# Pacing the indirect row gathers in the summing phase with filler work on the GpSimd queue

A Trainium2 kernel in raw Bass, reviewed for correctness before it was run.

## The reference

~~~python
import numpy as np
import jax
import jax.numpy as jnp
def _softmax(x, axis=-1):
    return jax.nn.softmax(x, axis=axis)
def _gelu(x):
    return jax.nn.gelu(x, approximate=True)
def _silu(x):
    return jax.nn.silu(x)
def _sigmoid(x):
    return jax.nn.sigmoid(x)
def _layernorm(x, axis=-1, eps=1e-05):
    m = jnp.mean(x, axis=axis, keepdims=True)
    v = jnp.var(x, axis=axis, keepdims=True)
    return (x - m) / jnp.sqrt(v + eps)
def _scatter_add(tgt, idx, src, axis=0):
    return tgt.at[idx].add(src)
def _segment_sum(src, seg, n):
    return jax.ops.segment_sum(src, seg, n)
kernel_name = 'mk_gnn_resnorm_d4_gnn_r8_2075d3'
def setup_inputs(seed: int=0):
    np.random.seed(seed)
    _w = jnp.asarray
    def _rec_inputs():
        import jax
        import jax.numpy as jnp
        _gk = jax.random.key(seed)
        x = -0.0005121 + 1.001 * jax.random.normal(jax.random.fold_in(_gk, 1), (12500, 32), jnp.float32)
        _s = jax.random.randint(jax.random.fold_in(_gk, 2), (100000,), 0, 12500, jnp.int32)
        _d = jax.random.randint(jax.random.fold_in(_gk, 3), (100000,), 0, 12500, jnp.int32)
        _loop = jnp.arange(12500, dtype=jnp.int32)
        src = jnp.concatenate([_s, _d, _loop])
        dst = jnp.concatenate([_d, _s, _loop])
        _o = jnp.argsort(dst, stable=True)
        src = src[_o]
        dst = dst[_o]
        edge_attr_32 = -0.00010739 + 0.99994 * jax.random.normal(jax.random.fold_in(_gk, 12), (212500, 32), jnp.float32)
        edge_weight = jax.random.uniform(jax.random.fold_in(_gk, 14), (212500,), jnp.float32, 0.0, 1)
        return (x, src, dst, edge_attr_32, edge_weight)
    x, src, dst, edge_attr_32, edge_weight = _rec_inputs()
    def _L0_gnn_setup():
        import jax, jax.numpy as jnp
        import numpy as np
        N_NODES = 12500
        N_EDGES = 200000
        F_IN = 32
        F_OUT = 32
        key = jax.random.key(seed)
        kx, kr, kc, kv, kw = jax.random.split(key, 5)
        x = jax.random.normal(kx, (N_NODES, F_IN), dtype=jnp.float32)
        rows = jnp.sort(jax.random.randint(kr, (N_EDGES,), 0, N_NODES, dtype=jnp.int64))
        cols = jax.random.randint(kc, (N_EDGES,), 0, N_NODES, dtype=jnp.int64)
        vals = jax.random.uniform(kv, (N_EDGES,), dtype=jnp.float32)
        weight = jax.random.normal(kw, (F_IN, F_OUT), dtype=jnp.float32) / np.sqrt(F_IN)
        return {'x': x, 'rows': rows, 'cols': cols, 'vals': vals, 'weight': weight}
    _L0_gnn_all = _L0_gnn_setup()
    _L0_gnn_in = {k: v for k, v in _L0_gnn_all.items() if k in ('weight',)}
    del _L0_gnn_all
    def _L1_gnn_setup():
        import jax, jax.numpy as jnp
        import numpy as np
        N_NODES = 6250
        N_EDGES = 100000
        C_IN = 32
        C_OUT = 32
        BN_EPS = 1e-05
        def batch_norm(h, gamma, beta):
            mean = jnp.mean(h, axis=0)
            var = jnp.mean((h - mean) ** 2, axis=0)
            return (h - mean) * jax.lax.rsqrt(var + BN_EPS) * gamma + beta
        key = jax.random.key(seed)
        ks = jax.random.split(key, 8)
        x = jax.random.normal(ks[0], (N_NODES, C_IN), dtype=jnp.float32)
        edge_index = jax.random.randint(ks[1], (2, N_EDGES), 0, N_NODES, dtype=jnp.int64)
        s1 = 1.0 / np.sqrt(2 * C_IN)
        s2 = 1.0 / np.sqrt(C_OUT)
        W1 = jax.random.uniform(ks[2], (2 * C_IN, C_OUT), jnp.float32, -s1, s1)
        b1 = jax.random.uniform(ks[3], (C_OUT,), jnp.float32, -s1, s1)
        W2 = jax.random.uniform(ks[4], (C_OUT, C_OUT), jnp.float32, -s2, s2)
        b2 = jax.random.uniform(ks[5], (C_OUT,), jnp.float32, -s2, s2)
        gamma1 = jnp.ones((C_OUT,), jnp.float32)
        beta1 = jnp.zeros((C_OUT,), jnp.float32)
        gamma2 = jnp.ones((C_OUT,), jnp.float32)
        beta2 = jnp.zeros((C_OUT,), jnp.float32)
        return {'x': x, 'W1': W1, 'b1': b1, 'gamma1': gamma1, 'beta1': beta1, 'W2': W2, 'b2': b2, 'gamma2': gamma2, 'beta2': beta2, 'edge_index': edge_index}
    _L1_gnn_all = _L1_gnn_setup()
    _L1_gnn_in = {k: v for k, v in _L1_gnn_all.items() if k in ('W1', 'b1', 'gamma1', 'beta1', 'W2', 'b2', 'gamma2', 'beta2')}
    del _L1_gnn_all
    def _L2_gnn_setup():
        import jax, jax.numpy as jnp
        import numpy as np
        N_NODES = 12500
        N_EDGES = 200000
        NUM_FEATURES = 32
        HIDDEN = 64
        def _gcn_conv(h, W, b, src, dst, norm, inv_deg, n_nodes):
            h = h @ W
            msg = h[src] * norm[:, None]
            agg = jax.ops.segment_sum(msg, dst, num_segments=n_nodes)
            agg = agg + h * inv_deg[:, None]
            return agg + b
        key = jax.random.key(seed)
        k_x, k_e, k_w1, k_b1, k_w2, k_b2 = jax.random.split(key, 6)
        X = jax.random.normal(k_x, (N_NODES, NUM_FEATURES), dtype=jnp.float32)
        connections = jax.random.randint(k_e, (2, N_EDGES), 0, N_NODES, dtype=jnp.int64)
        W1 = jax.random.normal(k_w1, (NUM_FEATURES, HIDDEN), dtype=jnp.float32) / np.sqrt(NUM_FEATURES)
        b1 = jnp.zeros((HIDDEN,), dtype=jnp.float32)
        W2 = jax.random.normal(k_w2, (HIDDEN, NUM_FEATURES), dtype=jnp.float32) / np.sqrt(HIDDEN)
        b2 = jnp.zeros((NUM_FEATURES,), dtype=jnp.float32)
        return {'X': X, 'connections': connections, 'W1': W1, 'b1': b1, 'W2': W2, 'b2': b2}
    _L2_gnn_all = _L2_gnn_setup()
    _L2_gnn_in = {k: v for k, v in _L2_gnn_all.items() if k in ('W1', 'b1', 'W2', 'b2')}
    del _L2_gnn_all
    def _L3_gnn_setup():
        import jax, jax.numpy as jnp
        import numpy as np
        N_NODES = 12500
        N_EDGES = 50000
        D = 32
        EH = 128
        STEPS = 6
        def _gru_cell(x, h, wih, whh, bih, bhh):
            gi = x @ wih.T + bih
            gh = h @ whh.T + bhh
            ir, iz, inn = jnp.split(gi, 3, axis=-1)
            hr, hz, hn = jnp.split(gh, 3, axis=-1)
            r = jax.nn.sigmoid(ir + hr)
            z = jax.nn.sigmoid(iz + hz)
            n = jnp.tanh(inn + r * hn)
            return (1.0 - z) * n + z * h
        key = jax.random.key(seed)
        ks = jax.random.split(key, 12)
        s = 0.05
        return {'n_feat': jax.random.normal(ks[0], (N_NODES, D), jnp.float32), 'e_feat': jax.random.normal(ks[1], (N_EDGES, D), jnp.float32), 'src': jax.random.randint(ks[2], (N_EDGES,), 0, N_NODES, jnp.int32), 'dst': jax.random.randint(ks[3], (N_EDGES,), 0, N_NODES, jnp.int32), 'lin0_w': jax.random.normal(ks[4], (D, D), jnp.float32) * s, 'lin0_b': jnp.zeros((D,), jnp.float32), 'en1_w': jax.random.normal(ks[5], (EH, D), jnp.float32) * s, 'en1_b': jnp.zeros((EH,), jnp.float32), 'en2_w': jax.random.normal(ks[6], (D * D, EH), jnp.float32) * s, 'en2_b': jnp.zeros((D * D,), jnp.float32), 'conv_bias': jnp.zeros((D,), jnp.float32), 'gru_wih': jax.random.normal(ks[7], (3 * D, D), jnp.float32) * s, 'gru_whh': jax.random.normal(ks[8], (3 * D, D), jnp.float32) * s, 'gru_bih': jnp.zeros((3 * D,), jnp.float32), 'gru_bhh': jnp.zeros((3 * D,), jnp.float32)}
    _L3_gnn_all = _L3_gnn_setup()
    _L3_gnn_in = {k: v for k, v in _L3_gnn_all.items() if k in ('lin0_w', 'lin0_b', 'en1_w', 'en1_b', 'en2_w', 'en2_b', 'conv_bias', 'gru_wih', 'gru_whh', 'gru_bih', 'gru_bhh')}
    del _L3_gnn_all
    return {'x': x, 'src': src, 'dst': dst, 'edge_attr_32': edge_attr_32, 'edge_weight': edge_weight, 'L0_gnn_weight': _L0_gnn_in['weight'], 'L1_gnn_W1': _L1_gnn_in['W1'], 'L1_gnn_b1': _L1_gnn_in['b1'], 'L1_gnn_gamma1': _L1_gnn_in['gamma1'], 'L1_gnn_beta1': _L1_gnn_in['beta1'], 'L1_gnn_W2': _L1_gnn_in['W2'], 'L1_gnn_b2': _L1_gnn_in['b2'], 'L1_gnn_gamma2': _L1_gnn_in['gamma2'], 'L1_gnn_beta2': _L1_gnn_in['beta2'], 'L2_gnn_W1': _L2_gnn_in['W1'], 'L2_gnn_b1': _L2_gnn_in['b1'], 'L2_gnn_W2': _L2_gnn_in['W2'], 'L2_gnn_b2': _L2_gnn_in['b2'], 'L3_gnn_lin0_w': _L3_gnn_in['lin0_w'], 'L3_gnn_lin0_b': _L3_gnn_in['lin0_b'], 'L3_gnn_en1_w': _L3_gnn_in['en1_w'], 'L3_gnn_en1_b': _L3_gnn_in['en1_b'], 'L3_gnn_en2_w': _L3_gnn_in['en2_w'], 'L3_gnn_en2_b': _L3_gnn_in['en2_b'], 'L3_gnn_conv_bias': _L3_gnn_in['conv_bias'], 'L3_gnn_gru_wih': _L3_gnn_in['gru_wih'], 'L3_gnn_gru_whh': _L3_gnn_in['gru_whh'], 'L3_gnn_gru_bih': _L3_gnn_in['gru_bih'], 'L3_gnn_gru_bhh': _L3_gnn_in['gru_bhh']}
def reference(x, src, dst, edge_attr_32, edge_weight, L0_gnn_weight, L1_gnn_W1, L1_gnn_b1, L1_gnn_gamma1, L1_gnn_beta1, L1_gnn_W2, L1_gnn_b2, L1_gnn_gamma2, L1_gnn_beta2, L2_gnn_W1, L2_gnn_b1, L2_gnn_W2, L2_gnn_b2, L3_gnn_lin0_w, L3_gnn_lin0_b, L3_gnn_en1_w, L3_gnn_en1_b, L3_gnn_en2_w, L3_gnn_en2_b, L3_gnn_conv_bias, L3_gnn_gru_wih, L3_gnn_gru_whh, L3_gnn_gru_bih, L3_gnn_gru_bhh):
    import jax
    import jax.numpy as jnp
    def _L0_gnn_ref(x, rows, cols, vals, weight):
        import jax, jax.numpy as jnp
        import numpy as np
        N_NODES = 12500
        N_EDGES = 200000
        F_IN = 32
        F_OUT = 32
        gathered = x[cols] * vals[:, None]
        z = jax.ops.segment_sum(gathered, rows, num_segments=x.shape[0])
        return z @ weight
    def _L1_gnn_ref(x, W1, b1, gamma1, beta1, W2, b2, gamma2, beta2, edge_index):
        import jax, jax.numpy as jnp
        import numpy as np
        N_NODES = 6250
        N_EDGES = 100000
        C_IN = 32
        C_OUT = 32
        BN_EPS = 1e-05
        def batch_norm(h, gamma, beta):
            mean = jnp.mean(h, axis=0)
            var = jnp.mean((h - mean) ** 2, axis=0)
            return (h - mean) * jax.lax.rsqrt(var + BN_EPS) * gamma + beta
        row, col = (edge_index[0], edge_index[1])
        ef = jnp.concatenate([x[row], x[col]], axis=-1)
        h = jax.nn.relu(batch_norm(ef @ W1 + b1, gamma1, beta1))
        h = jax.nn.relu(batch_norm(h @ W2 + b2, gamma2, beta2))
        out = jax.ops.segment_sum(h, row, num_segments=x.shape[0])
        return out
    def _L2_gnn_ref(X, connections, W1, b1, W2, b2):
        import jax, jax.numpy as jnp
        import numpy as np
        N_NODES = 12500
        N_EDGES = 200000
        NUM_FEATURES = 32
        HIDDEN = 64
        def _gcn_conv(h, W, b, src, dst, norm, inv_deg, n_nodes):
            h = h @ W
            msg = h[src] * norm[:, None]
            agg = jax.ops.segment_sum(msg, dst, num_segments=n_nodes)
            agg = agg + h * inv_deg[:, None]
            return agg + b
        n_nodes = X.shape[0]
        src, dst = (connections[0], connections[1])
        ones = jnp.ones(src.shape[0], dtype=X.dtype)
        deg = jax.ops.segment_sum(ones, dst, num_segments=n_nodes) + 1.0
        inv_sqrt = jax.lax.rsqrt(deg)
        norm = inv_sqrt[src] * inv_sqrt[dst]
        inv_deg = 1.0 / deg
        h = _gcn_conv(X, W1, b1, src, dst, norm, inv_deg, n_nodes)
        h = _gcn_conv(h, W2, b2, src, dst, norm, inv_deg, n_nodes)
        return jax.nn.relu(h)
    def _L3_gnn_ref(n_feat, e_feat, src, dst, lin0_w, lin0_b, en1_w, en1_b, en2_w, en2_b, conv_bias, gru_wih, gru_whh, gru_bih, gru_bhh):
        import jax, jax.numpy as jnp
        import numpy as np
        N_NODES = 12500
        N_EDGES = 50000
        D = 32
        EH = 128
        STEPS = 6
        def _gru_cell(x, h, wih, whh, bih, bhh):
            gi = x @ wih.T + bih
            gh = h @ whh.T + bhh
            ir, iz, inn = jnp.split(gi, 3, axis=-1)
            hr, hz, hn = jnp.split(gh, 3, axis=-1)
            r = jax.nn.sigmoid(ir + hr)
            z = jax.nn.sigmoid(iz + hz)
            n = jnp.tanh(inn + r * hn)
            return (1.0 - z) * n + z * h
        n_nodes = n_feat.shape[0]
        out = jax.nn.relu(n_feat @ lin0_w.T + lin0_b)
        h = out
        eh = jax.nn.relu(e_feat @ en1_w.T + en1_b)
        w_e = (eh @ en2_w.T + en2_b).reshape(-1, D, D)
        for _ in range(STEPS):
            msg = jnp.einsum('ei,eio->eo', out[src], w_e)
            agg = jax.ops.segment_sum(msg, dst, num_segments=n_nodes) + conv_bias
            m = jax.nn.relu(agg)
            h = _gru_cell(m, h, gru_wih, gru_whh, gru_bih, gru_bhh)
            out = h
        return out
    edge_index = jnp.stack([src, dst])
    x = _layernorm(x + _L0_gnn_ref(x, src, dst, edge_weight, L0_gnn_weight), axis=-1)
    x = _layernorm(x + _L1_gnn_ref(x, L1_gnn_W1, L1_gnn_b1, L1_gnn_gamma1, L1_gnn_beta1, L1_gnn_W2, L1_gnn_b2, L1_gnn_gamma2, L1_gnn_beta2, edge_index), axis=-1)
    x = _layernorm(x + _L2_gnn_ref(x, edge_index, L2_gnn_W1, L2_gnn_b1, L2_gnn_W2, L2_gnn_b2), axis=-1)
    x = _layernorm(x + _L3_gnn_ref(x, edge_attr_32, src, dst, L3_gnn_lin0_w, L3_gnn_lin0_b, L3_gnn_en1_w, L3_gnn_en1_b, L3_gnn_en2_w, L3_gnn_en2_b, L3_gnn_conv_bias, L3_gnn_gru_wih, L3_gnn_gru_whh, L3_gnn_gru_bih, L3_gnn_gru_bhh), axis=-1)
    return x
_drawn_inputs = setup_inputs
def setup_inputs(seed=0):
    import zlib
    import numpy as np
    out = dict(_drawn_inputs(seed))
    spreads = {'L1_gnn_gamma1': (1.0, 0.2),
     'L1_gnn_beta1': (0.0, 0.1),
     'L1_gnn_gamma2': (1.0, 0.2),
     'L1_gnn_beta2': (0.0, 0.1),
     'L2_gnn_b1': (0.0, 0.1),
     'L2_gnn_b2': (0.0, 0.1),
     'L3_gnn_lin0_b': (0.0, 0.1),
     'L3_gnn_en1_b': (0.0, 0.1),
     'L3_gnn_en2_b': (0.0, 0.1),
     'L3_gnn_conv_bias': (0.0, 0.1),
     'L3_gnn_gru_bih': (0.0, 0.1),
     'L3_gnn_gru_bhh': (0.0, 0.1)}
    factors = {}
    for name, (base, spread) in spreads.items():
        noise = np.random.default_rng([zlib.crc32(name.encode()), seed]).standard_normal(out[name].shape)
        drawn = base * np.exp(spread * noise) if base else spread * noise
        out[name] = jnp.asarray(drawn.astype(out[name].dtype))
    for name, factor in factors.items():
        out[name] = (out[name] * factor).astype(out[name].dtype)
    return out
~~~

## The kernel before

This version passed the check below.

Parts that the change does not touch are left out, as marked.

~~~python
from contextlib import ExitStack
import numpy as np
import concourse.bass as bass
from concourse import mybir
ALU = mybir.AluOpType
ACT = mybir.ActivationFunctionType
AX = mybir.AxisListType.X
F32 = mybir.dt.float32
BF16 = mybir.dt.bfloat16
I32 = mybir.dt.int32
P = 128
N = 12500
D = 32
E = 212500
NB = 100
LO = N // NB
CHUNK = 4096
CC = CHUNK // P
NCH = -(-E // CHUNK)
EP = NCH * CHUNK
COLS = EP // P
G = 16
NG = -(-((E + NB * (P - 1)) // P) // G)
NG += NG % 2
TILES = NG * G
SPARE = (EP - E + P - 1) // P
TT = TILES + SPARE
SR = 4
DR = 2 + D
EH = 128
HID = 64
STEPS = 6
EPS = 1e-5
PLACE = 32
W = NB * D
Q = NB // 4
GD = G * D
def build(nc, a, out):
    top = ExitStack()
    def dram(name, shape, dt=F32):
        return nc.dram_tensor(name, shape, dt).ap()
    class Phase(ExitStack):
        def __init__(self, tag):
            super().__init__()
            self.tag, self.sems = tag, []
        def sb(self, name, shape, dt=F32):
            return self.enter_context(nc.sbuf_tensor(f"{self.tag}_{name}", shape, dt))
        def ps(self, name, shape, dt=F32):
            return self.enter_context(nc.psum_tensor(f"{self.tag}_{name}", shape, dt))
        def sem(self, name):
            s = self.enter_context(nc.semaphore(f"{self.tag}_{name}"))
            self.sems.append(s)
            return s
        def end(self):
            with nc.Block() as block:
                @block.gpsimd
                def _(pool):
                    for s in self.sems:
                        pool.dma_reset(range(s.num, s.num + 1))
                        pool.sem_clear(s)
    src_bucket = dram("src_bucket", [EP], BF16)
    dst_bucket = dram("dst_bucket", [EP], BF16)
    src_lo = dram("src_lo", [EP])
    dst_lo = dram("dst_lo", [EP])
    by_src = dram("by_src", [P, TT, SR])
    by_dst = dram("by_dst", [P, TT, DR])
    dst_meta = dram("dst_meta", [P, TILES, 2])
    hid_t = dram("hid_t", [P, TILES * P])
    edge_h1 = dram("edge_h1", [P, TILES * D])
    edge_h2 = dram("edge_h2", [P, TILES * D])
    table = dram("table", [N + 1, D])
    wide_table = dram("wide_table", [N + 1, 2 * D])
    def nodes(t):
        return t[0:N, :].rearrange("(l b) f -> l b f", b=NB)
    with top:
        def sb(name, shape, dt=F32):
            return top.enter_context(nc.sbuf_tensor(name, shape, dt))
        ident = sb("ident", [P, P])
        ones = sb("ones", [P, P])
        ones_b = sb("ones_b", [P, 1], BF16)
        iota_lo = sb("iota_lo", [P, LO])
        iota_b16 = sb("iota_b16", [P, P], BF16)
        iota_p = sb("iota_p", [P, 1])
        before = sb("before", [P, P])
        same_f = sb("same_f", [P, P])
        eps_t = sb("eps_t", [P, 1])
        X = sb("X", [LO, W])
        ACC = sb("ACC", [LO, W])
        deg = sb("deg", [LO, NB])
        start_s = sb("start_s", [P, 1])
        start_d = sb("start_d", [P, 1])
        off_s = sb("off_s", [1, TILES], I32)
        off_d = sb("off_d", [1, TILES], I32)
        with Phase('const') as ph:
            ramp = ph.sb("ramp", [P, P])
            filled, made, done = ph.sem("filled"), ph.sem("made"), ph.sem("done")
            x_in = ph.sem("x_in")
            with nc.Block() as block:
                @block.sync
                def _(sp):
                    sp.dma_start(X[:, :], nodes(a["x"]).rearrange("l b f -> l (b f)")).then_inc(x_in, 16)
                    sp.dma_start(table[:, :], a["x"][:, :]).then_inc(x_in, 16)
                    sp.dma_start(wide_table[N:N + 1, :],
                                 a["zeros"][0:1, 0:2 * D]).then_inc(x_in, 16)
                    sp.wait_ge(x_in, 48)
                    sp.wait_ge(made, 4)
                    for i in range(4):
                        for j in range(4):
                            sp.dma_start(same_f[i * D:(i + 1) * D, j * D:(j + 1) * D],
                                         ident[0:D, 0:D]).then_inc(done, 16)
                    sp.wait_ge(done, 16 * 16)
                @block.gpsimd
                def _(pool):
                    pool.memset(ident[:, :], 0.0).then_inc(filled, 1)
                    pool.memset(before[:, :], 0.0).then_inc(filled, 1)
                    pool.wait_ge(filled, 2)
                    pool.affine_select(out=ident[:, :], in_=ident[:, :], compare_op=ALU.not_equal, fill=1.0,
                                       base=0, pattern=[[-1, P]], channel_multiplier=1).then_inc(made, 1)
                    pool.affine_select(out=before[:, :], in_=before[:, :], compare_op=ALU.is_ge, fill=1.0,
                                       base=0, pattern=[[-1, P]], channel_multiplier=1).then_inc(made, 1)
                    pool.iota(ramp[:, :], [[1, P]], base=0, channel_multiplier=0,
                              allow_small_or_imprecise_dtypes=True).then_inc(made, 1)
                    pool.iota(iota_p[:, :], [[0, 1]], base=0, channel_multiplier=1,
                              allow_small_or_imprecise_dtypes=True).then_inc(made, 1)
                @block.vector
                def _(dve):
                    dve.memset(ones[:, :], 1.0)
                    dve.memset(ones_b[:, :], 1.0)
                    dve.memset(eps_t[:, :], EPS)
                    dve.memset(ACC[:, :], 0.0)
                    dve.memset(deg[:, :], 0.0)
                    dve.wait_ge(made, 4)
                    dve.tensor_copy(iota_lo[:, :], ramp[:, 0:LO])
                    dve.tensor_copy(iota_b16[:, :], ramp[:, :])
                    dve.memset(before[:, NB:P], 0.0)
            ph.end()
        with Phase('keys') as ph:
            node = [ph.sb(f"node{k}", [P, COLS], I32) for k in range(2)]
            nf = ph.sb("nf", [P, COLS])
            qi = ph.sb("qi", [P, COLS], I32)
            fix = ph.sb("fix", [P, COLS])
            lo = [ph.sb(f"lo{k}", [P, COLS]) for k in range(2)]
            bucket = [ph.sb(f"bucket{k}", [P, COLS]) for k in range(2)]
            lo16 = [ph.sb(f"lo16{k}", [P, COLS], BF16) for k in range(2)]
            bucket16 = [ph.sb(f"bucket16{k}", [P, COLS], BF16) for k in range(2)]
            loaded, keyed, kept = ph.sem("loaded"), ph.sem("keyed"), ph.sem("kept")
            with nc.Block() as block:
                @block.sync
                def _(sp):
                    for k, name in enumerate(("src", "dst")):
                        sp.dma_start(node[k][:, :], a[name].rearrange("(p c) -> p c", p=P)).then_inc(loaded, 16)
                    for k, (bd, ld) in enumerate(((src_bucket, src_lo), (dst_bucket, dst_lo))):
                        sp.wait_ge(keyed, k + 1)
                        sp.dma_start(bd.rearrange("(p c) -> p c", p=P), bucket16[k][:, :]).then_inc(kept, 16)
                        sp.dma_start(ld.rearrange("(p c) -> p c", p=P), lo[k][:, :]).then_inc(kept, 16)
                    sp.wait_ge(kept, 64)
                @block.vector
                def _(dve):
                    dve.wait_ge(loaded, 32)
                    for k in range(2):
                        dve.tensor_copy(nf[:, :], node[k][:, :])
                        dve.drain()
                        dve.tensor_scalar(qi[:, :], nf[:, :], 1.0 / NB, None, ALU.mult)
                        dve.drain()
                        dve.tensor_copy(lo[k][:, :], qi[:, :])
                        dve.drain()
                        dve.scalar_tensor_tensor(out=bucket[k][:, :], in0=lo[k][:, :], scalar=-float(NB),
                                                 in1=nf[:, :], op0=ALU.mult, op1=ALU.add)
                        dve.drain()
                        dve.tensor_scalar(fix[:, :], bucket[k][:, :], 0.0, None, ALU.is_lt)
                        dve.drain()
                        dve.tensor_tensor(lo[k][:, :], lo[k][:, :], fix[:, :], ALU.subtract)
                        dve.drain()
                        dve.scalar_tensor_tensor(out=bucket[k][:, :], in0=fix[:, :], scalar=float(NB),
                                                 in1=bucket[k][:, :], op0=ALU.mult, op1=ALU.add)
                        dve.drain()
                        dve.tensor_scalar(fix[:, :], bucket[k][:, :], float(NB), None, ALU.is_ge)
                        dve.drain()
                        dve.tensor_tensor(lo[k][:, :], lo[k][:, :], fix[:, :], ALU.add)
                        dve.drain()
                        dve.scalar_tensor_tensor(out=bucket[k][:, :], in0=fix[:, :], scalar=-float(NB),
                                                 in1=bucket[k][:, :], op0=ALU.mult, op1=ALU.add)
                        dve.drain()
                        dve.tensor_scalar(fix[:, :], nf[:, :], float(N), float(NB), ALU.is_ge, ALU.mult)
                        dve.drain()
                        dve.tensor_tensor(bucket[k][:, :], bucket[k][:, :], fix[:, :], ALU.add)
                        dve.drain()
                        dve.tensor_copy(lo16[k][:, :], lo[k][:, :])
                        dve.drain()
                        dve.tensor_copy(bucket16[k][:, :], bucket[k][:, :]).then_inc(keyed, 1)
            ph.end()
            HG = 16
            HN = COLS // HG
# ... lines 194 to 254 left out
            RW = TILES // 4
# ... lines 256 to 299 left out
        def order(other, bucket_d, lo_d, recs, R, start):
            FILL = max(f for f in range(1, 64) if TT % f == 0)
            FILLS = TT // FILL
            K = NB + 1
            EARLY, PIECE = 8, 512
# ... lines 305 to 432 left out
        TMP = sb("TMP", [LO, W])
# ... lines 434 to 518 left out
                        dve.drain()
                        dve.tensor_tensor(f3(y), f3(y), per_bucket(m), ALU.subtract).then_inc(centred, 1)
                        dve.wait_ge(squared, 1)
                        dve.tensor_reduce(v[:, :], f3(sq), AX, ALU.add).then_inc(varied, 1)
                        dve.wait_ge(rooted, 1)
                        dve.reciprocal(v[:, :], v[:, :])
                        dve.drain()
                        dve.tensor_tensor(f3(to), f3(y), per_bucket(v), ALU.mult)
                    @block.scalar
                    def _(act):
                        act.wait_ge(centred, 1)
                        act.activation(sq[:, :], y[:, :], ACT.Square).then_inc(squared, 1)
                        act.wait_ge(varied, 1)
                        act.activation(v[:, :], v[:, :], ACT.Sqrt, bias=eps_t[0:LO, :],
                                       scale=1.0 / D).then_inc(rooted, 1)
                ph.end()
        def node_products(tag, source, rhs, take):
            with Phase(tag) as ph:
                turned = [ph.sb(f"turned{s}", [P, LO]) for s in range(2)]
                p_t = [ph.ps(f"p_t{s}", [P, 512]) for s in range(2)]
                p_o = [[ph.ps(f"p_o{s}{k}", [P, 512]) for k in range(len(rhs))] for s in range(2)]
                t_ok, c_ok, o_ok, taken = (ph.sem(n) for n in ("t_ok", "c_ok", "o_ok", "taken"))
                with nc.Block() as block:
                    @block.tensor
                    def _(pe):
                        def turn(q):
                            if q >= 2:
                                pe.wait_ge(c_ok, q - 1)
                            pe.transpose(p_t[q % 2][:, 0:LO], source[:, q * P:(q + 1) * P],
                                         ident[0:LO, 0:LO]).then_inc(t_ok, 1)
                        turn(0)
                        for q in range(Q):
                            if q + 1 < Q:
                                turn(q + 1)
                            pe.wait_ge(c_ok, q + 1)
                            if q >= 2:
                                pe.wait_ge(taken, q - 1)
                            for k, w in enumerate(rhs):
                                ins = pe.matmul(p_o[q % 2][k][0:LO, 0:P], turned[q % 2][:, :], w[:, :],
                                                start=True, stop=True)
                            ins.then_inc(o_ok, 1)
                    @block.scalar
                    def _(act):
                        for q in range(Q):
                            act.wait_ge(t_ok, q + 1)
                            if q >= 2:
                                act.wait_ge(o_ok, q - 1)
                            act.copy(turned[q % 2][:, :], p_t[q % 2][:, 0:LO]).then_inc(c_ok, 1)
                    @block.vector
                    def _(dve):
                        for q in range(Q):
                            dve.wait_ge(o_ok, q + 1)
                            take(dve, q, [p[0:LO, 0:P] for p in p_o[q % 2]]).then_inc(taken, 1)
                ph.end()
        def store_table(tag, parts):
            with Phase(tag) as ph:
                stored = ph.sem("stored")
                with nc.Block() as block:
                    @block.sync
                    def _(sp):
                        for to, of in parts:
                            sp.dma_start(to, of).then_inc(stored, 16)
                        sp.wait_ge(stored, 16 * len(parts))
                ph.end()
        def clear(t):
            with nc.Block() as block:
                @block.vector
                def _(dve):
                    dve.memset(t[:, :], 0.0)
        AHEAD = 2 * G
        def add_sums(dve, ph_added, summed, p_sum, off, acc, g, s, bufs=2):
            dve.load(add_regs, off[0:1, bass.ds(g * G, G)])
            dve.wait_ge(summed, g + (bufs + 1))
            for j in range(G):
                at = dve.snap(add_regs[j], min_val=0, max_val=W - D)
                to = acc[0:LO, bass.ds(at, D)]
                dve.wait_ge(ph_added, g * G + (j + bufs * G))
                dve.tensor_tensor(to, to, p_sum[s][0:LO, j * D:(j + 1) * D], ALU.add).then_inc(ph_added, 1)
        class EdgeNetwork:
            def __init__(self, ph):
                self.rec = [ph.sb(f"rec{s}", [P, G, DR]) for s in range(2)]
                self.head = [ph.sb(f"head{s}", [P, G, 2]) for s in range(2)]
                self.attr = [ph.sb(f"attr{s}", [P, GD]) for s in range(2)]
                self.attr_t = [ph.sb(f"attr_t{s}", [P, 4 * P]) for s in range(2)]
                self.hid = [ph.sb(f"hid{s}", [P, G * P]) for s in range(2)]
                self.p_t = [ph.ps(f"p_t{s}", [P, 512]) for s in range(2)]
                self.p_e = [ph.ps(f"p_e{n}", [P, 512]) for n in range(4)]
                self.rec_in = [ph.sem(f"rec_in{s}") for s in range(2)]
                self.kept = [ph.sem(f"kept{s}") for s in range(2)]
                self.parted, self.turned, self.copied, self.mapped, self.relued, self.fetched, self.storing = (
                    ph.sem(n) for n in ("parted", "turned", "copied", "mapped", "relued", "fetched", "storing"))
            def start_sp(self, sp):
                for s in range(2):
                    sp.sem_inc(self.kept[s], 32)
            def start_dve(self, dve):
                dve.sem_inc(self.parted, 2)
            def start_act(self, act):
                act.sem_inc(self.copied, 2)
                act.sem_inc(self.relued, 4)
                act.sem_inc(self.mapped, 8)
            def fetch(self, sp, i, s):
                g = i * 2 + s
                sp.wait_ge(self.parted, g + 1)
                sp.sem_inc(self.fetched, 1)
                sp.dma_start(self.rec[s][:, :, :], by_dst[:, bass.ds(g * G, G), :]).then_inc(self.rec_in[s], 16)
            def store(self, sp, i, s):
                g = i * 2 + s
                sp.wait_ge(self.relued, g * 4 + 8)
                sp.sem_inc(self.storing, 1)
                sp.dma_start(dst_meta[:, bass.ds(g * G, G), :], self.head[s][:, :, :]).then_inc(self.kept[s], 16)
                sp.dma_start(hid_t[:, bass.ds(g * (G * P), G * P)], self.hid[s][:, :]).then_inc(self.kept[s], 16)
            def end(self, sp):
                for s in range(2):
                    sp.wait_ge(self.kept[s], NG // 2 * 32 + 32)
            def part(self, dve, i, s):
                dve.wait_ge(self.rec_in[s], i * 16 + 16)
                dve.wait_ge(self.copied, i * 2 + (s + 1))
                dve.wait_ge(self.kept[s], i * 32 + 32)
                dve.tensor_copy(self.attr[s][:, :].rearrange("p (t f) -> p t f", f=D), self.rec[s][:, :, 2:DR])
                dve.tensor_copy(self.head[s][:, :, :], self.rec[s][:, :, 0:2]).then_inc(self.parted, 1)
            def turn(self, pe, i, s):
                g = i * 2 + s
                pe.wait_ge(self.parted, g + 3)
                pe.wait_ge(self.copied, g + 1)
                for k in range(4):
                    ins = pe.transpose(self.p_t[s][:, k * P:(k + 1) * P], self.attr[s][:, k * P:(k + 1) * P], ident[:, :])
                ins.then_inc(self.turned, 1)
            def times(self, pe, i, s):
                g = i * 2 + s
                pe.wait_ge(self.copied, g + 3)
                for n in range(4):
                    pe.wait_ge(self.relued, g * 4 + (n + 1))
                    pe.matmul(self.p_e[n][:, :], en1[n][:, :], self.attr_t[s][:, :],
                              start=True, stop=True).then_inc(self.mapped, 1)
            def copy(self, act, i, s):
                g = i * 2 + s
                act.wait_ge(self.turned, g + 1)
                act.wait_ge(self.mapped, g * 4 + 4)
                act.copy(self.attr_t[s][:, :], self.p_t[s][:, :]).then_inc(self.copied, 1)
            def relu(self, act, i, s):
                g = i * 2 + s
                to = self.hid[s][:, :].rearrange("p (k n e) -> p n k e", k=4, n=4)
                act.wait_ge(self.kept[s], i * 32 + 32)
                for n in range(4):
                    act.wait_ge(self.mapped, g * 4 + (n + 9))
                    act.activation(to[:, n, :, :], self.p_e[n][:, :].rearrange("p (k e) -> p k e", k=4), ACT.Relu,
                                   bias=en1b[:, :]).then_inc(self.relued, 1)
        NBUF = max(n for n in range(2, 6) if NG % n == 0)
        SUMW = -(-W // 512) * 512
        def sum_rows(tag, meta, tab, off, acc):
            with Phase(tag) as ph:
                mt = [ph.sb(f"mt{s}", [P, G, 2]) for s in range(NBUF)]
                xg = [ph.sb(f"xg{s}", [P, G, D]) for s in range(NBUF)]
                hit = [ph.sb(f"hit{s}", [P, G, LO]) for s in range(NBUF)]
                p_acc = ph.ps("p_acc", [P, SUMW])
                meta_in = [ph.sem(f"meta_in{s}") for s in range(NBUF)]
                rows_in = [ph.sem(f"rows_in{s}") for s in range(NBUF)]
                hits, summed, cleared, begun = (ph.sem(n) for n in ("hits", "summed", "cleared", "begun"))
                with nc.Block() as block:
                    @block.sync
                    def _(sp):
                        def fetch(i, s):
                            sp.dma_start(mt[s][:, :, :], meta[:, bass.ds((i * NBUF + s) * G, G), :]).then_inc(meta_in[s], 16)
                        for s in range(NBUF):
                            fetch(0, s)
                        with sp.Fori(0, NG // NBUF - 1) as i:
                            for s in range(NBUF):
                                sp.wait_ge(hits, i * NBUF + (s + 1))
                                sp.wait_ge(rows_in[s], i * (16 * G) + 16 * G)
                                sp.sem_inc(begun, 1)
                                fetch(i + 1, s)
                    @block.gpsimd
                    def _(pool):
                        with pool.Fori(0, NG // NBUF) as i:
                            for s in range(NBUF):
                                pool.wait_ge(meta_in[s], i * 16 + 16)
                                pool.wait_ge(summed, i * NBUF + (s + 1))
                                pool.sem_inc(begun, 1)
                                for j in range(G):
                                    pool.indirect_dma_start(
                                        xg[s][:, j, :], None, tab[:, :],
                                        bass.IndirectOffsetOnAxis(ap=mt[s][:, j, 0:1].bitcast(I32), axis=0)).then_inc(rows_in[s], 16)
                    @block.vector
                    def _(dve):
                        dve.memset(p_acc[:, :], 0.0).then_inc(cleared, 1)
                        with dve.Fori(0, NG // NBUF) as i:
                            for s in range(NBUF):
                                dve.wait_ge(meta_in[s], i * 16 + 16)
                                dve.wait_ge(summed, i * NBUF + (s + 1))
                                for j in range(G):
                                    ins = dve.tensor_scalar(hit[s][:, j, :], iota_lo[:, :], mt[s][:, j, 1:2], None,
                                                            ALU.is_equal)
                                ins.then_inc(hits, 1)
                        dve.wait_ge(summed, NG + NBUF)
                        dve.tensor_copy(acc[:, :], p_acc[0:LO, 0:W])
                    @block.tensor
                    def _(pe):
                        pe.sem_inc(summed, NBUF)
                        pe.wait_ge(cleared, 1)
                        with pe.Fori(0, NG // NBUF) as i:
                            for s in range(NBUF):
                                g = i * NBUF + s
                                pe.load(row_regs, off[0:1, bass.ds(g * G, G)])
                                pe.wait_ge(hits, g + 1)
                                pe.wait_ge(rows_in[s], i * (16 * G) + 16 * G)
                                for j in range(G):
                                    at = pe.snap(row_regs[j], min_val=0, max_val=W - D)
                                    ins = pe.matmul(p_acc[0:LO, bass.ds(at, D)], hit[s][:, j, :], xg[s][:, j, :],
                                                    start=False, stop=True, skip_group_check=True)
                                ins.then_inc(summed, 1)
                ph.end()
        def gather_sum(tag, meta, mr, tab, weighted, off, acc, edges=False):
            with Phase(tag) as ph:
                net = EdgeNetwork(ph) if edges else None
                mt = [ph.sb(f"mt{s}", [P, G, mr]) for s in range(2)]
                xg = [ph.sb(f"xg{s}", [P, G, D]) for s in range(2)]
                hit = [ph.sb(f"hit{s}", [P, G, LO]) for s in range(2)]
                p_sum = [ph.ps(f"p_sum{s}", [P, 512]) for s in range(2)]
                meta_in = [ph.sem(f"meta_in{s}") for s in range(2)]
                rows_in = [ph.sem(f"rows_in{s}") for s in range(2)]
                hits, summed, added, begun = (ph.sem(n) for n in ("hits", "summed", "added", "begun"))
                with nc.Block() as block:
                    @block.sync
                    def _(sp):
                        def fetch(i, s):
                            sp.wait_ge(summed, i * 2 + (s + 1))
                            sp.sem_inc(begun, 1)
                            sp.dma_start(mt[s][:, :, :], meta[:, bass.ds((i * 2 + s) * G, G), :]).then_inc(meta_in[s], 16)
                            if net:
                                net.fetch(sp, i, s)
                        def store(i, s):
                            if net:
                                net.store(sp, i, s)
                        if net:
                            net.start_sp(sp)
                        fetch(0, 0)
                        with sp.Fori(0, NG // 2 - 1) as i:
                            fetch(i, 1)
                            store(i, 0)
                            fetch(i + 1, 0)
                            store(i, 1)
                        fetch(NG // 2 - 1, 1)
                        store(NG // 2 - 1, 0)
                        store(NG // 2 - 1, 1)
                        if net:
                            net.end(sp)
                    if net:
                        @block.scalar
                        def _(act):
                            net.start_act(act)
                            with act.Fori(0, NG // 2) as i:
                                for s in range(2):
                                    net.copy(act, i, s)
                                    net.relu(act, i, s)
                    @block.gpsimd
                    def _(pool):
                        with pool.Fori(0, NG // 2) as i:
                            for s in range(2):
                                pool.wait_ge(meta_in[s], i * 16 + 16)
                                pool.wait_ge(summed, i * 2 + (s + 1))
                                pool.sem_inc(begun, 1)
                                for j in range(G):
                                    pool.indirect_dma_start(
                                        xg[s][:, j, :], None, tab[:, :],
                                        bass.IndirectOffsetOnAxis(ap=mt[s][:, j, 0:1].bitcast(I32), axis=0)).then_inc(rows_in[s], 16)
                    @block.vector
                    def _(dve):
                        def find(i, s):
                            dve.wait_ge(meta_in[s], i * 16 + 16)
                            dve.wait_ge(summed, i * 2 + (s + 1))
                            for j in range(G):
                                if weighted:
                                    ins = dve.tensor_scalar(hit[s][:, j, :], iota_lo[:, :], mt[s][:, j, 1:2],
                                                            mt[s][:, j, 2:3], ALU.is_equal, ALU.mult)
                                else:
                                    ins = dve.tensor_scalar(hit[s][:, j, :], iota_lo[:, :], mt[s][:, j, 1:2],
                                                            None, ALU.is_equal)
                            ins.then_inc(hits, 1)
                            if net:
                                net.part(dve, i, s)
                        if net:
                            net.start_dve(dve)
                        dve.sem_inc(added, AHEAD)
                        find(0, 0)
                        with dve.Fori(0, NG // 2 - 1) as i:
                            find(i, 1)
                            add_sums(dve, added, summed, p_sum, off, acc, i * 2, 0)
                            find(i + 1, 0)
                            add_sums(dve, added, summed, p_sum, off, acc, i * 2 + 1, 1)
                        find(NG // 2 - 1, 1)
                        add_sums(dve, added, summed, p_sum, off, acc, NG - 2, 0)
                        add_sums(dve, added, summed, p_sum, off, acc, NG - 1, 1)
                    @block.tensor
                    def _(pe):
                        pe.sem_inc(summed, 2)
                        with pe.Fori(0, NG // 2) as i:
                            for s in range(2):
                                if net:
                                    net.turn(pe, i, s)
                                pe.wait_ge(hits, i * 2 + (s + 1))
                                pe.wait_ge(rows_in[s], i * (16 * G) + 16 * G)
                                pe.wait_ge(added, (i * 2 + s) * G + G)
                                for j in range(G):
                                    ins = pe.matmul(p_sum[s][0:LO, j * D:(j + 1) * D], hit[s][:, j, :], xg[s][:, j, :],
                                                    start=True, stop=True)
                                ins.then_inc(summed, 1)
                                if net:
                                    net.times(pe, i, s)
                ph.end()
        gather_sum("l0", by_src, SR, table, True, off_s, ACC, edges=True)
        def plus_x(dve, q, p):
            cols = slice(q * P, (q + 1) * P)
            return dve.tensor_tensor(TMP[:, cols], X[:, cols], p[0], ALU.add)
        node_products("l0w", ACC, [w0], plus_x)
        layer_norm("l0n", TMP, X)
        def halves(dve, q, p):
            cols = slice(q * P, (q + 1) * P)
            dve.tensor_copy(TMP[:, cols], p[0])
            return dve.tensor_copy(ACC[:, cols], p[1])
        node_products("l1h", X, [w1a, w1b], halves)
        store_table("l1t", [(nodes(table), f3(ACC)), (table[N:N + 1, :], zero_row(D))])
        sums = sb("sums", [P, GD])
        squares = sb("squares", [P, GD])
        scale1, shift1 = sb("scale1", [P, 1]), sb("shift1", [P, 1])
        scale2, shift2 = sb("scale2", [P, D]), sb("shift2", [P, D])
        def tally(dve, v, sq, squared, n):
            dve.tensor_tensor(sums[:, :], sums[:, :], v, ALU.add)
            dve.wait_ge(squared, n)
            return dve.tensor_tensor(squares[:, :], squares[:, :], sq, ALU.add)
        with Phase("l1a") as ph:
            mt = [ph.sb(f"mt{s}", [P, G, SR]) for s in range(2)]
            xg = [ph.sb(f"xg{s}", [P, GD]) for s in range(2)]
            hit = [ph.sb(f"hit{s}", [P, G, LO]) for s in range(2)]
            hit_t = [ph.sb(f"hit_t{s}", [LO, 4 * P]) for s in range(2)]
            h = [ph.sb(f"h{s}", [P, GD]) for s in range(2)]
            sq = [ph.sb(f"sq{s}", [P, GD]) for s in range(2)]
            p_t = [ph.ps(f"p_t{s}", [P, 512]) for s in range(2)]
            p_h = [ph.ps(f"p_h{s}", [P, 512]) for s in range(2)]
# ... lines 857 to 1011 left out
        with Phase("l1b") as ph:
            RING, TURNS = 4, NG // 4
            LAST = NG - 4 * TURNS
# ... lines 1015 to 1151 left out
        with Phase("l1c") as ph:
            SETS = NBUF
# ... lines 1154 to 1248 left out
        V = sb("V", [LO, W])
# ... lines 1250 to 1317 left out
        STATE = sb("STATE", [LO, NB, 2 * D])
        SUMS = STATE[:, :, :].rearrange("l b f -> l (b f)")
# ... lines 1320 to 1384 left out
        with nc.Fori(0, STEPS) as step:
            with Phase("l3m") as ph:
                HD = D * D
                OWN = 20 * D
                REST = HD - OWN
                RING = 4
# ... lines 1391 to 1403 left out
                LATE, LATER = 2, 4
                EARLY = 4
                MATS, USED, POOLED, MSGS, SUMMED, ADDED = 2 * G, 2, RING, RING, 2 * G, 2 * G
# ... lines 1407 to 1694 left out
def kernel(**inputs):
# ... lines 1696 to 1699 left out
    for name, v in arranged(inputs).items():
        arrays[f"in_{name}"] = np.ascontiguousarray(v)
        args[name] = nc.dram_tensor(f"in_{name}", v.shape, mybir.dt.from_np(v.dtype), kind="ExternalInput").ap()
    out = nc.dram_tensor("out_x", (N, D), F32, kind="ExternalOutput").ap()
# ... lines 1704 to 1707 left out
~~~

## The change

The summing phase `sum_rows` issues sixteen indirect gathers per group from the GpSimd queue, back to back, up to five groups ahead of the TensorEngine. The change spaces those gathers out by placing a short memset after each one. The memsets go to a private scratch tile `pause`, whose four slots of `PAUSE` columns are used in rotation. No other engine uses the tile, and the gather, hit and accumulate scheme keeps its present semaphores.

~~~diff
--- before.py
+++ after.py
@@ -34,8 +34,9 @@
 PLACE = 32
 W = NB * D
 Q = NB // 4
 GD = G * D
+PAUSE = 192
 def build(nc, a, out):
     top = ExitStack()
     def dram(name, shape, dt=F32):
         return nc.dram_tensor(name, shape, dt).ap()
@@ -670,8 +671,9 @@
                 mt = [ph.sb(f"mt{s}", [P, G, 2]) for s in range(NBUF)]
                 xg = [ph.sb(f"xg{s}", [P, G, D]) for s in range(NBUF)]
                 hit = [ph.sb(f"hit{s}", [P, G, LO]) for s in range(NBUF)]
                 p_acc = ph.ps("p_acc", [P, SUMW])
+                pause = ph.sb("pause", [P, 4, PAUSE])
                 meta_in = [ph.sem(f"meta_in{s}") for s in range(NBUF)]
                 rows_in = [ph.sem(f"rows_in{s}") for s in range(NBUF)]
                 hits, summed, cleared, begun = (ph.sem(n) for n in ("hits", "summed", "cleared", "begun"))
                 with nc.Block() as block:
@@ -697,8 +699,9 @@
                                 for j in range(G):
                                     pool.indirect_dma_start(
                                         xg[s][:, j, :], None, tab[:, :],
                                         bass.IndirectOffsetOnAxis(ap=mt[s][:, j, 0:1].bitcast(I32), axis=0)).then_inc(rows_in[s], 16)
+                                    pool.memset(pause[:, j % 4, :], 0.0)
                     @block.vector
                     def _(dve):
                         dve.memset(p_acc[:, :], 0.0).then_inc(cleared, 1)
                         with dve.Fori(0, NG // NBUF) as i:
~~~

## The check

The check is the build for the chip, then a run in the instruction-level simulator with its race detector on. The run must end, and the outputs must be finite and agree with the reference within bounds. The ways it can end:

A. it passes
B. a data race: two accesses to the same memory (SBUF, PSUM or DRAM) that nothing orders, a PSUM bank conflict among them
C. a semaphore race: a wait that different increments can meet, or an increment or clear that is not ordered with a wait and can change what the wait sees
D. deadlock or hang: instructions wait on each other for ever, whether the build finds the cycle, the simulator stops, or the run times out
E. NaN or inf turns up in an output or on the way
F. wrong values: finite, but they differ from the reference by more than the check allows
G. a read of memory that was never written or still holds another tile's data, or an access out of bounds
H. the build refuses the kernel: no space, an operand or instruction that the hardware rules do not allow, or a check of the builder such as low-precision accumulation
I. the chip stops the program with an error

## The review, before the run

The only new instruction is `pool.memset(pause[:, j % 4, :], 0.0)`, issued after each gather. The only new memory is `pause = ph.sb("pause", [P, 4, PAUSE])`.

**Writes to `pause`, the least trusted place.** GpSimd alone writes the tile and nothing reads it, so no result depends on its content. Slot k is written at j = k, k+4, k+8 and k+12 of every group. These memsets carry no increment, and within a group there is no wait or drain between two writes of one slot.

Elsewhere the kernel orders same-engine dependences explicitly. Examples are `pool.wait_ge(filled, 2)` before `affine_select`, the drains in the keys phase, and the wait on `ph_added` in `add_sums`. Those are reads after writes, whereas this is a write after a write.

Each Q7 core serves the same sixteen partitions in every memset and handles its instructions in order. The Trainium skill's GPSIMD Engine Reference limits its warning to a Pool instruction that reads partitions written by a different core, and there is no such read here. Between two writes of one slot stand three other memsets and four gathers. The kernel already relies on ordered completion within an engine: only the last of sixteen hit writes carries `ins.then_inc(hits, 1)`. A detector that demands a semaphore even for a same-engine write after write would object here, and this is the main way to fail.

**End of phase.** The last memset has no semaphore, and its bytes are reused by later phases. The block's exit must order it. The passing kernel already depends on that exit: `dve.memset(ones[:, :], 1.0)` and the final `dve.tensor_copy(acc[:, :], p_acc[0:LO, 0:W])` have no increment and are used in later blocks. `ph.end()` then runs on GpSimd itself.

**Space.** NG = 110 and TILES = 1760, so NBUF = 5. Per partition the phase held 640 B of `mt`, 10,240 B of `xg` and 40,000 B of `hit`. `pause` adds 4·192·4 = 3,072 B, for about 54 KB. The visible long-lived tiles (X, ACC, TMP, perhaps V and STATE, two 7,040 B offset rows) come to roughly 95 KB with small tables. That is well below the roughly 208 KiB usable. PSUM is unchanged: SUMW = 3584 floats is seven of eight banks.

**Semaphores.** The memset neither waits nor increments, so all counts stand.
- `rows_in[s]` gains 16·16 = 256 per trip, which matches `i * (16 * G) + 16 * G` on SP and PE.
- Before group g's gathers GpSimd needs `summed >= g+1`. With PE's initial 5, group g−5 has finished reading `xg[s]`, and PE's earlier wait on `rows_in[s]` has passed.
- SP refetches `mt[s]` only after both `hits` and `rows_in[s]`, so the offsets and keys have been consumed.
- `fetch(0, s)` plus 21 loop trips gives 22 loads per slot for 22 consumer trips.

**Deadlock.** A memset depends on no other engine. VectorE may hold the shared SBUF port pair during its fp32 `tensor_scalar`, but that lock is released when the instruction ends. It costs time only. The filler is 1,760 short memsets per call, too few to threaten the run's end.

**Shapes and legality.** The slice is [128, 192] fp32 in SBUF with unit step. `j` is a Python integer, so `j % 4` is static and at most 3. GpSimd memset is already used on `ident`, and no PSUM operand is involved.

**Uninitialised reads and numerics.** `pause` is never read. Gather destinations, `hit` and the accumulation into `p_acc` are untouched. Delaying a gather cannot change results, because PE waits for the full row count and consumes tiles in the same order.

Chances: A 0.66, B 0.26, C 0.01, D 0.02, E 0.005, F 0.015, G 0.005, H 0.02, I 0.005.

Forecast: A.

## The result

The version failed with a data race.

~~~text
RaceCondition: Single-core race (core 0)
WRITE(l2a_pause) without proper synchronization with prior op WRITE(l2a_pause) which is Pool instruction #6862, but this WRITE is only synchronized with Pool instructions through #6860.
Prior Instruction I-6772 :  PL Memset out=[dt.float32@l2a_pause_set:[[768, 128], [1, 192]]] mode=Const constant=0 
Current Instruction I-6788 :  PL Memset out=[dt.float32@l2a_pause_set:[[768, 128], [1, 192]]] mode=Const constant=0 
~~~

## The repair

A later version passed the same check. Against the failing version:

~~~diff
--- before.py
+++ after.py
@@ -666,47 +666,50 @@
                                    bias=en1b[:, :]).then_inc(self.relued, 1)
         NBUF = max(n for n in range(2, 6) if NG % n == 0)
         SUMW = -(-W // 512) * 512
         def sum_rows(tag, meta, tab, off, acc):
             with Phase(tag) as ph:
                 mt = [ph.sb(f"mt{s}", [P, G, 2]) for s in range(NBUF)]
                 xg = [ph.sb(f"xg{s}", [P, G, D]) for s in range(NBUF)]
                 hit = [ph.sb(f"hit{s}", [P, G, LO]) for s in range(NBUF)]
                 p_acc = ph.ps("p_acc", [P, SUMW])
-                pause = ph.sb("pause", [P, 4, PAUSE])
+                pause = ph.sb("pause", [P, PAUSE])
+                paused = ph.sem("paused")
                 meta_in = [ph.sem(f"meta_in{s}") for s in range(NBUF)]
                 rows_in = [ph.sem(f"rows_in{s}") for s in range(NBUF)]
                 hits, summed, cleared, begun = (ph.sem(n) for n in ("hits", "summed", "cleared", "begun"))
                 with nc.Block() as block:
                     @block.sync
                     def _(sp):
                         def fetch(i, s):
                             sp.dma_start(mt[s][:, :, :], meta[:, bass.ds((i * NBUF + s) * G, G), :]).then_inc(meta_in[s], 16)
                         for s in range(NBUF):
                             fetch(0, s)
                         with sp.Fori(0, NG // NBUF - 1) as i:
                             for s in range(NBUF):
                                 sp.wait_ge(hits, i * NBUF + (s + 1))
                                 sp.wait_ge(rows_in[s], i * (16 * G) + 16 * G)
                                 sp.sem_inc(begun, 1)
                                 fetch(i + 1, s)
                     @block.gpsimd
                     def _(pool):
+                        pool.sem_inc(paused, 1)
                         with pool.Fori(0, NG // NBUF) as i:
                             for s in range(NBUF):
                                 pool.wait_ge(meta_in[s], i * 16 + 16)
                                 pool.wait_ge(summed, i * NBUF + (s + 1))
                                 pool.sem_inc(begun, 1)
                                 for j in range(G):
                                     pool.indirect_dma_start(
                                         xg[s][:, j, :], None, tab[:, :],
                                         bass.IndirectOffsetOnAxis(ap=mt[s][:, j, 0:1].bitcast(I32), axis=0)).then_inc(rows_in[s], 16)
-                                    pool.memset(pause[:, j % 4, :], 0.0)
+                                    pool.wait_ge(paused, (i * NBUF + s) * G + (j + 1))
+                                    pool.memset(pause[:, :], 0.0).then_inc(paused, 1)
                     @block.vector
                     def _(dve):
                         dve.memset(p_acc[:, :], 0.0).then_inc(cleared, 1)
                         with dve.Fori(0, NG // NBUF) as i:
                             for s in range(NBUF):
                                 dve.wait_ge(meta_in[s], i * 16 + 16)
                                 dve.wait_ge(summed, i * NBUF + (s + 1))
                                 for j in range(G):
                                     ins = dve.tensor_scalar(hit[s][:, j, :], iota_lo[:, :], mt[s][:, j, 1:2], None,
~~~

## Which parts matter

Each of these was run through the same check:

- only the part of the repair at lines 675 to 675 (from `pause = ph.sb("pause", [P, 4, PAUSE])`) of the failing version: was refused by the build ("IndexError: too many indices for AP: access pattern is 2-dimensional, but 3 were indexed /   line 1708, in kernel: build(nc, args, out) /   line 1251, in build: sum_rows("l2a", dst_meta, table, off_d, ACC)")
- the repair without its part at lines 694 to 694 (from `with pool.Fori(0, NG // NBUF) as i:`) of the failing version: deadlocked ("DeadlockException: Deadlock detected! / simulate(): machine quiescent with 6 timeline(s) still parked — deadlock: /   core 0 I-15626: parked on SemWait { wait: SyncWait { sync_type: semaphore, id: 235, ant_name: Some("l2a_meta_in0"), wait_mode: sem_ge_reg, wait_value: None, wait_reg: Some("DVE_tmp_7371") }, receive_overhead_ns: 11 }")
- the repair without its part at lines 703 to 703 (from `pool.memset(pause[:, j % 4, :], 0.0)`) of the failing version: was refused by the build ("IndexError: too many indices for AP: access pattern is 2-dimensional, but 3 were indexed /   line 1709, in kernel: build(nc, args, out) /   line 1252, in build: sum_rows("l2a", dst_meta, table, off_d, ACC)")

## Why

The fault is the single line `pool.memset(pause[:, j % 4, :], 0.0)`. It writes the same bytes again and again, increments nothing, and waits for nothing.

In each group of sixteen, slot 0 is written at j = 0, 4, 8 and 12, and the other slots follow the same pattern. Between two writes of one slot GpSimd issues four gathers and three other memsets. Within a group there is no wait or drain among them, and the only increments are the gathers' own on `rows_in[s]`. The only waits in the loop, on `meta_in[s]` and `summed`, stand at the head of the group.

Those waits do not help across groups either. `summed` follows from `hits` and `rows_in[s]`, and `rows_in[s]` is raised by the gathers. No increment belongs to a memset of `pause`, so no wait is aimed at one finishing. Rotating over four slots makes the rewrite later but does not order it.

The message says exactly this. Both operations are `PL Memset` on `l2a_pause_set:[[768, 128], [1, 192]]`. The row step 768 is 4 · 192, and the run of 192 is one slot. The earlier write is Pool instruction #6862, and the later one is synchronised only through #6860. The earlier memset is therefore past the last Pool instruction known to be complete. For these memsets the checker did not take program order on the GpSimd queue as completion. This says nothing of other engines: TensorE's matmuls of one group write `p_acc` at columns that can coincide, with no wait between them, and that code passed.

The repair adds a semaphore that carries the missing order:
- `.then_inc(paused, 1)` makes each memset announce its completion.
- `pool.wait_ge(paused, (i * NBUF + s) * G + (j + 1))` holds the next one. Counting memsets from zero as n = (i·NBUF + s)·G + j, the wait asks for n + 1. The seed gives 1 and the n earlier memsets give n, so every memset waits for all earlier ones.
- `pool.sem_inc(paused, 1)` is the seed.

The seed's own run shows what it does. At n = 0 the wait for 1 stands in GpSimd's code just before the memset that would raise `paused`. Without the seed, GpSimd waits for an instruction queued behind its own wait. Only the first gather has been issued, so `rows_in[0]` can reach 16 of the 256 that SP and TensorE ask for. SP then never refetches, and VectorE, after five groups on the seeded `summed`, stops at `meta_in0` in its second trip. That is the parked wait which the tool printed.

The repair really orders the writes; it does not merely hide them from the checker. Shrinking `pause` to one slot is not what orders them. It is possible because the writes are now strictly serial. The new shape and the new index belong together: the declaration part alone, and the repair without the memset part, were both refused with the `IndexError`. Four slots with the same increment, seed and wait should serve equally well (not run). The repair leaves `PAUSE`, the gathers and the existing semaphores as they were.

Some points are not settled:
- No run keeps the four slots and adds only the semaphore.
- The message prints no offset, so it does not name the slot.
- The instruction ids 16 apart are not counted out to values of j.
- No run shows what ended the known order at #6860.

## On a chip

Probably only the checker objects: the code writes the same zeros every time, and nothing reads `pause`, so the order of the writes cannot change a result. The Trainium skill's GPSIMD Engine Reference says that each Q7 core handles its own sixteen partitions of every instruction and starts the next one after finishing its share. Its warning concerns a read of partitions that a different core wrote, and no such read occurs here; no run on a chip is shown.

## The review in hindsight

The review found the right place, called it least trusted and gave B 0.26, but forecast A. It set aside the kernel's explicit ordering with "Those are reads after writes, whereas this is a write after a write." That assumed the checker treats the two cases differently, and no line shows it does for GpSimd.

The second step was "The kernel already relies on ordered completion within an engine: only the last of sixteen hit writes carries `ins.then_inc(hits, 1)`." There another engine waits on that increment, and the wait is what proves that the earlier writes are complete. For `pause` there is neither an increment nor a wait, so the example does not carry over.

The passing code held a pattern to compare with, though not a proof, since the wait below is needed anyway because TensorE reads `hit[s]`. When VectorE rewrites `hit[s]` on the next trip, it first passes `dve.wait_ge(summed, i * NBUF + (s + 1))`. That reaches back through TensorE's wait on `hits` to VectorE's own earlier writes. Asking which wait does the same for `pause[:, j % 4, :]` finds none.

The claim about the end of the phase holds up: in the repaired version nothing waits for the last memset's increment either, and it passed. The counts on the existing semaphores were also right.

## What to carry to other kernels

When a change adds an instruction that rewrites a buffer, find the increment that proves the earlier write complete and the wait that consumes it (or a drain between the two, as VectorE uses in the keys phase), even when one engine does both writes and nobody reads them (TensorE's matmuls against each other, as in `p_acc` here, apart). Queue order and rotation over four slots did not satisfy this race detector for GpSimd memsets. If an instruction waits on its own predecessor's semaphore, check the first trip: where the count includes a seed and the seed is missing, as in the run here, the queue stops behind its own wait.
